# A change to a kernel

A Trainium2 kernel in Tile. Each change is traced through the code before it is run; then its result is given, and at the end why.

## The inputs

From the reference program:

~~~python
kernel_name = 'mk_conv_preact_d4_conv_nhwc32_5b8aab'
~~~

The reference program's inputs, by name, type and shape:

~~~text
x: float32 [1, 256, 256, 32]
L0_conv_ln_gamma: float32 [32]
L0_conv_ln_beta: float32 [32]
L0_conv_Wq: float32 [32, 256]
L0_conv_Wk: float32 [32, 256]
L0_conv_Wv: float32 [32, 256]
L0_conv_Wg: float32 [32, 256]
L0_conv_Wo: float32 [256, 32]
L0_conv_bo: float32 [32]
L3_conv_W_lat: float32 [32, 128]
L3_conv_b_lat: float32 [128]
L3_conv_W_cell: float32 [2, 256, 512]
L3_conv_b_cell: float32 [2, 512]
L3_conv_gn_gamma: float32 [2, 512]
L3_conv_gn_beta: float32 [2, 512]
L3_conv_W_out: float32 [128, 32]
L3_conv_b_out: float32 [32]
~~~

## The kernel

This version passes the check below.

~~~python
from contextlib import ExitStack
import numpy as np
import concourse.bass as bass
import concourse.tile as tile
from concourse import mybir
from concourse.masks import make_identity
from concourse._compat import with_exitstack
F32 = mybir.dt.float32
AF = mybir.ActivationFunctionType
ALU = mybir.AluOpType
AX = mybir.AxisListType
PSUM = bass.MemoryType.PSUM
S = 256
T = 256
C = 32
J = 4
NB = T // J
P = 128
H = 128
L = 2
D = 256
GN_EPS = 1e-5
LN_EPS = 1e-5
SOBEL_EPS = 1e-6
CELL_EPS = 1e-5
K_GN, K_CEN, K_AVG, K_SOBEL = 0, 1, 2, 3
NK = 3 + 10
def _constants():
    eye = np.eye(C)
    group = np.kron(np.ones((J, J)), np.kron(np.eye(C // 2), np.ones((2, 2)))) / (2 * J)
    avg = np.kron(np.eye(J), np.full((C, C), 1.0 / C))
    cen = np.eye(P) - avg
    pool = np.zeros((T, T))
    for w in range(T):
        near = [v for v in (w - 1, w, w + 1) if 0 <= v < T]
        pool[w, near] = 1.0 / len(near)
    diff = np.eye(T, k=-1) - np.eye(T, k=1)
    smooth = np.eye(T, k=-1) + 2 * np.eye(T) + np.eye(T, k=1)
    mats = [group, cen, avg]
    for op in (diff @ pool, smooth @ pool):
        op = op / 12.0
        for out_b, in_b in ((1, 0), (1, 1), (1, 2), (0, 0), (NB - 1, NB - 1)):
            part = op[out_b * J : out_b * J + J, in_b * J : in_b * J + J]
            mats.append(np.kron(part.T, eye))
    return np.ascontiguousarray(np.stack(mats, axis=1).astype(np.float32))
@with_exitstack
def net_kernel(
    ctx: ExitStack,
    tc: tile.TileContext,
    x: bass.AP,
    ln_gamma: bass.AP,
    ln_beta: bass.AP,
    w_v: bass.AP,
    w_g: bass.AP,
    w_o: bass.AP,
    b_o: bass.AP,
    w_lat: bass.AP,
    b_lat: bass.AP,
    w_cell: bass.AP,
    b_cell: bass.AP,
    gn_gamma: bass.AP,
    gn_beta: bass.AP,
    w_out: bass.AP,
    b_out: bass.AP,
    consts: bass.AP,
    out: bass.AP,
):
    nc = tc.nc
    x_nat = x.rearrange("b (h p) w c -> p (b h) w c", p=P)
    out_nat = out.rearrange("b (h p) w c -> p (b h) w c", p=P)
    cp = ctx.enter_context(tc.tile_pool(name="const", bufs=1))
    big = ctx.enter_context(tc.tile_pool(name="big", bufs=1))
    small = ctx.enter_context(tc.tile_pool(name="small", bufs=2))
    second = ExitStack()
    big2 = second.enter_context(tc.tile_pool(name="big2", bufs=1))
    xa = big.tile([P, NB, S], F32, name="xa")
    xb = big2.tile([P, NB, S], F32, name="xb")
    ident = cp.tile([P, P], F32, name="ident")
    make_identity(nc, ident)
    kt = cp.tile([P, NK, P], F32, name="kt")
    nc.scalar.dma_start(out=kt, in_=consts)
    def eps_tile(value, name):
        t = cp.tile([P, 1], F32, name=name)
        nc.gpsimd.memset(t, value)
        return t
    gn_eps = eps_tile(GN_EPS, "gn_eps")
    ln_eps = eps_tile(LN_EPS, "ln_eps")
    sobel_eps = eps_tile(SOBEL_EPS, "sobel_eps")
    def per_channel(v, name):
        t = cp.tile([P, 1], F32, name=name)
        for j in range(J):
            nc.gpsimd.dma_start(out=t[j * C : (j + 1) * C, :], in_=v.rearrange("(c o) -> c o", o=1))
        return t
    gamma4 = per_channel(ln_gamma, "gamma4")
    beta4 = per_channel(ln_beta, "beta4")
    bo4 = per_channel(b_o, "bo4")
    bout4 = per_channel(b_out, "bout4")
    def four_times(w, n, name):
        t = cp.tile([P, n], F32, name=name)
        for j in range(J):
            nc.gpsimd.dma_start(out=t[j * C : (j + 1) * C, :], in_=w)
        return t
    wv4 = four_times(w_v, D, "wv4")
    wg4 = four_times(w_g, D, "wg4")
    wo = cp.tile([P, D // P, C], F32, name="wo")
    nc.gpsimd.dma_start(out=wo, in_=w_o.rearrange("(k p) c -> p k c", p=P))
    NST = NB // 2
    def new_stats():
        return small.tile([P, NST, nc.vector.BN_STATS_DIM], F32, name="stats")
    def group_norm(stats, psum):
        mv = small.tile([P, nc.vector.BN_AGGR_DIM], F32, name="mv")
        nc.vector.bn_aggr(mv, stats)
        pm = psum.tile([P, 1], F32, name="pm", tag="pm", bufs=1)
        nc.tensor.matmul(pm, lhsT=kt[:, K_GN, :], rhs=mv[:, 0:1], start=True, stop=True)
        mean = small.tile([P, 1], F32, name="mean")
        nc.vector.tensor_copy(mean, pm)
        d = small.tile([P, 1], F32, name="d")
        nc.vector.tensor_sub(d, mv[:, 0:1], mean)
        q = small.tile([P, 1], F32, name="q")
        nc.vector.scalar_tensor_tensor(q, d, d, mv[:, 1:2], ALU.mult, ALU.add)
        pv = psum.tile([P, 1], F32, name="pv", tag="pm", bufs=1)
        nc.tensor.matmul(pv, lhsT=kt[:, K_GN, :], rhs=q, start=True, stop=True)
        std = small.tile([P, 1], F32, name="std")
        nc.scalar.activation(std, pv, AF.Sqrt, bias=gn_eps)
        scale = small.tile([P, 1], F32, name="scale")
        nc.vector.reciprocal(scale, std)
        bias = small.tile([P, 1], F32, name="bias")
        nc.vector.scalar_tensor_tensor(bias, mean, -1.0, scale, ALU.mult, ALU.mult)
        return scale, bias
    stats = new_stats()
    WL = 32
    with tc.tile_pool(name="nat", bufs=3) as natp, tc.tile_pool(
        name="ps_in", bufs=4, space=PSUM
    ) as ps_in:
        for w0 in range(0, T, WL):
            nat = natp.tile([P, 2, WL, C], F32, name="nat")
            for h in range(2):
                nc.sync.dma_start(out=nat[:, h], in_=x_nat[:, h, w0 : w0 + WL, :])
            for b2 in range(WL // (2 * J)):
                pt = ps_in.tile([P, 2, 2, P], F32, name="pt")
                for b in range(2):
                    for h in range(2):
                        lo = (b2 * 2 + b) * J
                        nc.tensor.transpose(
                            pt[:, b, h, :],
                            nat[:, h, lo : lo + J, :].rearrange("p w c -> p (w c)"),
                            ident,
                        )
                blk = w0 // J + b2 * 2
                dst = xa[:, blk : blk + 2, :].rearrange("p b s -> p (b s)")
                nc.scalar.copy(dst, pt.rearrange("p b h s -> p (b h s)"))
                nc.vector.bn_stats(stats[:, blk // 2, :], dst)
        gn = group_norm(stats, ps_in)
    KS = NST // 4
    pairs = [(g * KS + ks, g, ks) for ks in range(KS) for g in range(4)]
    def pair(t, k):
        return t[:, 2 * k : 2 * k + 2, :].rearrange("p b s -> p (b s)")
    with tc.tile_pool(name="ln", bufs=4) as lnp:
        avg = lnp.tile([P, KS, KS, J], F32, name="avg", bufs=1)
        nc.gpsimd.memset(avg, 0.0)
        for ks in range(KS):
            nc.gpsimd.tensor_copy(avg[:, ks, ks, :], kt[:, K_AVG, 0:P:C])
        spread = lnp.tile([P, KS * J, C], F32, name="spread", bufs=1)
        for g in range(4):
            rows = slice(g * C, (g + 1) * C)
            nc.gpsimd.tensor_copy(
                spread[rows], ident[rows, rows].unsqueeze(2).to_broadcast([C, KS * J, C])
            )
        rstd = lnp.tile([P, 2 * S], F32, name="rstd", bufs=1)
        with tc.tile_pool(name="ps_ln", bufs=6, space=PSUM) as ps_ln, tc.tile_pool(
            name="ps_var", bufs=1, space=PSUM
        ) as ps_var:
            cen = lnp.tile([P, P], F32, name="cen", bufs=1)
            nc.vector.tensor_scalar(cen, kt[:, K_CEN, :], gn[0], None, ALU.mult)
            pcb = ps_var.tile([P, 1], F32, name="pcb")
            nc.tensor.matmul(pcb, lhsT=kt[:, K_CEN, :], rhs=gn[1], start=True, stop=True)
            cb = lnp.tile([P, 1], F32, name="cb", bufs=1)
            nc.vector.tensor_copy(cb, pcb)
            pvar = ps_var.tile([P, 2 * S], F32, name="pvar")
            sqs = {}
            def variance(k, g, ks):
                nc.tensor.matmul(
                    pvar[g * C : (g + 1) * C, :],
                    lhsT=avg[:, ks].rearrange("p k j -> p (k j)"),
                    rhs=sqs.pop(k),
                    start=ks == 0,
                    stop=ks == KS - 1,
                )
            for i, (k, g, ks) in enumerate(pairs):
                pc = ps_ln.tile([P, 2 * S], F32, name="pc")
                nc.tensor.matmul(pc, lhsT=cen, rhs=pair(xa, k), start=True, stop=True)
                sqs[k] = lnp.tile([P, 2 * S], F32, name="sq", bufs=10)
                nc.scalar.activation(sqs[k], pc, AF.Square, bias=cb)
                nc.vector.tensor_scalar(pair(xb, k), pc, cb, None, ALU.add)
                if g == 3 and ks:
                    for q in pairs[i - 7 : i - 3]:
                        variance(*q)
            for q in pairs[-4:]:
                variance(*q)
            std = lnp.tile([P, 2 * S], F32, name="std", bufs=1)
            nc.scalar.activation(std, pvar, AF.Sqrt, bias=ln_eps)
            nc.vector.reciprocal(rstd, std)
        with tc.tile_pool(name="ps_sp", bufs=8, space=PSUM) as ps_sp:
            for k, g, ks in pairs:
                rows = slice(g * C, (g + 1) * C)
                pb = ps_sp.tile([P, 2 * S], F32, name="pb")
                nc.tensor.matmul(
                    pb,
                    lhsT=spread[rows, ks * J : (ks + 1) * J, :].rearrange("p j c -> p (j c)"),
                    rhs=rstd[rows, :],
                    start=True,
                    stop=True,
                )
                nc.vector.tensor_mul(pair(xb, k), pair(xb, k), pb)
                nc.gpsimd.tensor_scalar(
                    pair(xb, k), pair(xb, k), gamma4, beta4, ALU.mult, ALU.add
                )
    stats = new_stats()
    with tc.tile_pool(name="at", bufs=3) as atp, tc.tile_pool(
        name="ps_g", bufs=4, space=PSUM
    ) as ps_g, tc.tile_pool(name="ps_v", bufs=4, space=PSUM) as ps_v:
        gates, gated = {}, {}
        def inner(w, u, j, ps):
            i, half = divmod(u, 2)
            k = pairs[i][0]
            rows = slice(j * C, (j + 1) * C)
            mn = xb[rows, 2 * k : 2 * k + 2, :].rearrange("p b s -> p (b s)")
            nc.tensor.matmul(
                ps, lhsT=w[rows, half * P : (half + 1) * P], rhs=mn, start=True, stop=True
            )
            return ps
        def gate(u):
            pgs = [
                inner(wg4, u, j, ps_g.tile([P, 2 * S], F32, name="pg")) for j in range(J)
            ]
            for j, pg in enumerate(pgs):
                gates[u, j] = sg = atp.tile([P, 2 * S], F32, name="sg", bufs=8)
                nc.scalar.activation(sg, pg, AF.Sigmoid)
        def value(u):
            pvs = [
                inner(wv4, u, j, ps_v.tile([P, 2 * S], F32, name="pv")) for j in range(J)
            ]
            for j, pv in enumerate(pvs):
                gated[u, j] = o = atp.tile([P, 2 * S], F32, name="o", bufs=17)
                nc.vector.tensor_mul(o, pv, gates.pop((u, j)))
        def project(i):
            po = ps_g.tile([P, 2 * S], F32, name="pg")
            for half in range(2):
                for j in range(J):
                    nc.tensor.matmul(
                        po[j * C : (j + 1) * C, :],
                        lhsT=wo[:, half, :],
                        rhs=gated.pop((2 * i + half, j)),
                        start=half == 0,
                        stop=half == 1,
                    )
            dst = pair(xa, pairs[i][0])
            nc.vector.scalar_tensor_tensor(dst, po, bo4, dst, ALU.add, ALU.add)
            nc.vector.bn_stats(stats[:, i, :], dst)
        with tc.manual_schedule():
            gate(0)
            for i in range(NST):
                value(2 * i)
                gate(2 * i + 1)
                value(2 * i + 1)
                if i + 1 < NST:
                    gate(2 * i + 2)
                if i >= 1:
                    project(i - 1)
            project(NST - 1)
    with tc.tile_pool(name="ps_gn", bufs=1, space=PSUM) as ps_gn:
        gn = group_norm(stats, ps_gn)
    RING = 8
    Q = P // 2
    def sobel_layer(src, dst, scale, bias):
        stats = new_stats()
        stack = ExitStack()
        kp = stack.enter_context(tc.tile_pool(name="sobk", bufs=1))
        sp = stack.enter_context(tc.tile_pool(name="sob", bufs=2))
        ps_s = stack.enter_context(tc.tile_pool(name="ps_s", bufs=3, space=PSUM))
        ps_c = stack.enter_context(tc.tile_pool(name="ps_c", bufs=2, space=PSUM))
        along = [kp.tile([P, RING, S], F32, name="sh"), kp.tile([P, RING, S], F32, name="dh")]
        pps = [kp.tile([P, 2, S + 2], F32, name=f"pp{i}") for i in range(2)]
        for pp in pps:
            nc.gpsimd.memset(pp[:, :, 0 : S + 2 : S + 1], 0.0)
        v = {}
        def flat(t):
            return t.rearrange("p b s -> p (b s)")
        def ring(k):
            b = 2 * k % RING
            return slice(b, b + 2)
        def normalize(k):
            for key, t in (
                ("xp", ps_c.tile([P, 2, S], F32, name="xp")),
                ("xn", sp.tile([P, 2, S], F32, name="xn")),
            ):
                v[key, k] = t
                nc.scalar.activation(
                    flat(t), pair(src, k), AF.Identity, scale=scale, bias=bias
                )
        def twos(k):
            u = v["u", k] = sp.tile([P, 2, S - 1], F32, name="u")
            xn, xp = v.pop(("xn", k)), v["xp", k]
            nc.vector.tensor_add(u, xn[:, :, 0 : S - 1], xp[:, :, 1:S])
        def ends(k):
            nc.scalar.mul(
                pps[k % 2][:, :, 1 : S + 1 : S - 1], v["u", k][:, :, 0 : S - 1 : S - 2], 1.5
            )
        def threes(k):
            u, xp = v.pop(("u", k)), v.pop(("xp", k))
            nc.vector.tensor_add(pps[k % 2][:, :, 2:S], u[:, :, 0 : S - 2], xp[:, :, 2:S])
        def fours(k):
            pp = pps[k % 2]
            w = v["v", k] = sp.tile([P, 2, S + 1], F32, name="v")
            nc.vector.tensor_add(w, pp[:, :, 0 : S + 1], pp[:, :, 1 : S + 2])
        def smooth(k):
            w = v.pop(("v", k))
            nc.gpsimd.tensor_add(along[0][:, ring(k), :], w[:, :, 0:S], w[:, :, 1 : S + 1])
        def difference(k):
            pp = pps[k % 2]
            nc.gpsimd.tensor_sub(along[1][:, ring(k), :], pp[:, :, 0:S], pp[:, :, 2 : S + 2])
        def centre(k, which):
            pg = v["pg", which, k] = ps_s.tile([P, 2, S], F32, name=f"pg{which}")
            k0 = K_SOBEL + 5 * which
            b = 2 * k % RING
            if 0 < k < NST - 1:
                nc.tensor.matmul(
                    flat(pg),
                    lhsT=kt[:, k0 + 1, :],
                    rhs=flat(along[which][:, ring(k), :]),
                    start=True,
                    stop=False,
                )
                return
            for i in range(2):
                m = 3 if 2 * k + i == 0 else 4 if 2 * k + i == NB - 1 else 1
                nc.tensor.matmul(
                    pg[:, i, :],
                    lhsT=kt[:, k0 + m, :],
                    rhs=along[which][:, b + i, :],
                    start=i == 0,
                    stop=False,
                )
        def edges(k, which):
            pg = v["pg", which, k]
            k0 = K_SOBEL + 5 * which
            sides = []
            for m, first, rows, cols in (
                (0, 2 * k - 1, slice(Q, P), slice(0, Q)),
                (2, 2 * k + 1, slice(0, Q), slice(Q, P)),
            ):
                blocks = [(n, n - first) for n in (first, first + 1) if 0 <= n < NB]
                parts = []
                if len(blocks) == 2 and (first + 1) % RING:
                    b = first % RING
                    parts.append((flat(along[which][rows, b : b + 2, :]), flat(pg[cols])))
                else:
                    for n, i in blocks:
                        parts.append((along[which][rows, n % RING, :], pg[cols, i, :]))
                sides.append([(kt[rows, k0 + m, cols], rhs, out) for rhs, out in parts])
            while any(sides):
                for side in sides:
                    if side:
                        w, rhs, out = side.pop(0)
                        nc.tensor.matmul(out, lhsT=w, rhs=rhs, start=False, stop=not side)
        def square(k, which):
            pg = flat(v["pg", which, k])
            sq = pg if which else sp.tile([P, 2 * S], F32, name="sq")
            v["sq", which, k] = sq
            nc.scalar.activation(sq, pg, AF.Square)
        def total(k):
            ss = v["ss", k] = sp.tile([P, 2 * S], F32, name="ss")
            nc.vector.tensor_add(ss, v.pop(("sq", 0, k)), v["sq", 1, k])
        def root(k):
            mag = v["mag", k] = v.pop(("sq", 1, k))
            nc.scalar.activation(mag, v.pop(("ss", k)), AF.Sqrt, bias=sobel_eps)
        def residual(k):
            nc.vector.tensor_add(pair(dst, k), pair(src, k), v.pop(("mag", k)))
        def statistics(k):
            nc.vector.bn_stats(stats[:, k, :], pair(dst, k))
        every = 4.0
        parts = [
            (-1.45, normalize, ()),
            (0.0, twos, ()),
            (0.66, ends, ()),
            (0.66, threes, ()),
            (1.32, fours, ()),
            (1.4, difference, ()),
            (2.05, smooth, ()),
            (2.6 + 4.0, centre, (1,)),
            (3.46 + 4.0, centre, (0,)),
            (0.3 + 8.0, edges, (1,)),
            (1.35 + 8.0, edges, (0,)),
            (1.5 + 8.0, square, (1,)),
            (2.5 + 8.0, square, (0,)),
            (3.2 + 8.0, total, ()),
            (0.0 + 12.0, root, ()),
            (1.98 + 12.0, residual, ()),
            (2.6 + 12.0, statistics, ()),
        ]
        todo = [
            (k * every + when, k, part, args) for k in range(NST) for when, part, args in parts
        ]
        todo.sort(key=lambda e: e[:2])
        with tc.manual_schedule():
            for _, k, part, args in todo:
                part(k, *args)
        stack.close()
        with tc.tile_pool(name="ps_n", bufs=1, space=PSUM) as ps_n:
            return group_norm(stats, ps_n)
    gn = sobel_layer(xa, xb, *gn)
    gn = sobel_layer(xb, xa, *gn)
    second.close()
    lw = ctx.enter_context(tc.tile_pool(name="lw", bufs=1))
    weights, plain = recurrent_weights(
        tc, lw, kt, ident, bout4, gn, w_lat, b_lat, w_cell, b_cell, gn_gamma, gn_beta, w_out
    )
    with tc.If(plain > 0) as arms:
        recurrence(tc, xa, out_nat, ident, weights, True)
    with arms.Else():
        recurrence(tc, xa, out_nat, ident, weights, False)
KX = C + 1
X1 = 64
def recurrent_weights(
    tc, lw, kt, ident, bout4, gn, w_lat, b_lat, w_cell, b_cell, gn_gamma, gn_beta, w_out
):
    nc = tc.nc
    G = 4 * H
    stack = ExitStack()
    tmp = stack.enter_context(tc.tile_pool(name="lwt", bufs=1))
    wc = lw.tile([P, L, 2, G], F32, name="wc")
    for l in range(L):
        nc.scalar.dma_start(out=wc[:, l], in_=w_cell[l].rearrange("(k p) m -> p k m", p=P))
    wm = tmp.tile([P, L * 2 * 4], F32, name="wm")
    wcg = wc.rearrange("p l k (g m) -> p (l k g) m", g=4)
    nc.vector.tensor_reduce(wm, wcg, AX.X, ALU.add)
    nc.vector.tensor_scalar_mul(wm, wm, 1.0 / H)
    for i in range(L * 2 * 4):
        nc.vector.tensor_scalar(wcg[:, i, :], wcg[:, i, :], wm[:, i : i + 1], None, ALU.subtract)
    bc = tmp.tile([KX, L, G], F32, name="bc")
    nc.gpsimd.memset(bc, 0.0)
    nc.scalar.dma_start(out=bc[C : C + 1], in_=b_cell.rearrange("(o l) m -> o l m", o=1))
    bm = tmp.tile([KX, L * 4], F32, name="bm")
    bcg = bc.rearrange("p l (g m) -> p (l g) m", g=4)
    nc.vector.tensor_reduce(bm, bcg, AX.X, ALU.add)
    nc.vector.tensor_scalar_mul(bm, bm, 1.0 / H)
    for i in range(L * 4):
        nc.vector.tensor_scalar(bcg[:, i, :], bcg[:, i, :], bm[:, i : i + 1], None, ALU.subtract)
    lat = tmp.tile([KX, H], F32, name="lat")
    nc.scalar.dma_start(out=lat[0:C, :], in_=w_lat)
    nc.scalar.dma_start(out=lat[C:KX, :], in_=b_lat.rearrange("(o p) -> o p", o=1))
    wout = lw.tile([P, C], F32, name="wout")
    nc.scalar.dma_start(out=wout, in_=w_out)
    gb = tmp.tile([1, 2, L * G], F32, name="gb")
    nc.scalar.dma_start(out=gb[:, 0, :], in_=gn_gamma.rearrange("(o l) m -> o (l m)", o=1))
    nc.scalar.dma_start(out=gb[:, 1, :], in_=gn_beta.rearrange("(o l) m -> o (l m)", o=1))
    off = tmp.tile([1, 2, L * G], F32, name="off")
    nc.vector.tensor_scalar(off[:, 0, :], gb[:, 0, :], 1.0, None, ALU.is_equal)
    nc.vector.tensor_scalar(off[:, 1, :], gb[:, 1, :], 0.0, None, ALU.is_equal)
    least = tmp.tile([1, 1], F32, name="least")
    nc.vector.tensor_reduce(least, off.rearrange("p k m -> p (k m)"), AX.X, ALU.min)
    flag = tmp.tile([1, 1], mybir.dt.int32, name="flag")
    nc.vector.tensor_copy(flag, least)
    plain = nc.values_load(flag, min_val=0, max_val=1)
    gam = lw.tile([P, L, G], F32, name="gam")
    bet = lw.tile([P, L, G], F32, name="bet")
    ones = tmp.tile([1, P], F32, name="ones")
    nc.gpsimd.memset(ones, 1.0)
    fx = lw.tile([P, L, G], F32, name="fx")
    e4 = lw.tile([P, P], F32, name="e4")
    nc.gpsimd.memset(e4, 0.0)
    cst4 = lw.tile([P, 1], F32, name="cst4")
    with tc.tile_pool(name="ps_w", bufs=2, space=PSUM) as ps_w:
        for i, dst in enumerate((gam, bet)):
            for l in range(L):
                pb = ps_w.tile([P, G], F32, name="pb")
                nc.tensor.matmul(
                    pb, lhsT=ones, rhs=gb[:, i, l * G : (l + 1) * G], start=True, stop=True
                )
                nc.scalar.copy(dst[:, l, :], pb)
        latt = tmp.tile([P, KX], F32, name="latt")
        pl = ps_w.tile([P, KX], F32, name="pl", bufs=1)
        nc.tensor.transpose(pl, lat, ident[:KX, :KX])
        nc.scalar.copy(latt, pl)
        lat4 = tmp.tile([P, J, C], F32, name="lat4")
        wout4 = tmp.tile([P, J, C], F32, name="wout4")
        for j in range(J):
            nc.vector.tensor_copy(lat4[:, j, :], latt[:, 0:C])
            nc.vector.tensor_copy(wout4[:, j, :], wout)
        sb = tmp.tile([KX, X1 + KX], F32, name="sb")
        nc.gpsimd.memset(sb, 0.0)
        for m in (0, X1):
            nc.gpsimd.memset(sb[C:KX, m + C : m + KX], 1.0)
            nc.vector.tensor_scalar(sb[0:C, m : m + C], ident[0:C, 0:C], gn[0][0:C], None, ALU.mult)
            nc.vector.tensor_copy(sb[0:C, m + C : m + KX], gn[1][0:C])
        for l in range(L):
            pf = ps_w.tile([KX, G], F32, name="pb")
            nc.tensor.matmul(pf, lhsT=latt, rhs=wc[:, l, 0, :], start=True, stop=True)
            nc.vector.tensor_add(bc[:, l, :], bc[:, l, :], pf)
            pg = ps_w.tile([X1 + KX, G], F32, name="pb")
            nc.tensor.matmul(pg, lhsT=sb, rhs=bc[:, l, :], start=True, stop=True)
            nc.scalar.copy(fx[0 : X1 + KX, l, :], pg)
        pe = ps_w.tile([P, C], F32, name="pe", bufs=1)
        nc.tensor.matmul(
            pe, lhsT=lat4.rearrange("p j c -> p (j c)"), rhs=wout, start=True, stop=True
        )
        for j in range(J):
            rows = slice(j * C, (j + 1) * C)
            nc.vector.tensor_copy(e4[rows, rows], pe[rows, :])
        nc.vector.tensor_add(e4, e4, ident)
        pk = ps_w.tile([P, 1], F32, name="pk", bufs=1)
        nc.tensor.matmul(pk, lhsT=e4, rhs=gn[1], start=True, stop=False)
        nc.tensor.matmul(
            pk,
            lhsT=wout4.rearrange("p j c -> p (j c)"),
            rhs=latt[:, C:KX],
            start=False,
            stop=True,
        )
        nc.vector.tensor_add(cst4, pk, bout4)
        nc.vector.scalar_tensor_tensor(e4, e4, gn[0], ident, ALU.mult, ALU.add)
    stack.close()
    return (wc, fx, gam, bet, e4, cst4, wout), plain
PERIOD = 8.82
PLAN = {
    (0, 0): dict(m=0.0, sq=1.64, rd=2.4, pw=3.16, nz=4.25, sg=5.29, tg=5.72, fc=5.89, ig=6.1, c=6.55),
    (0, 1): dict(m=4.5, sq=6.14, rd=6.81, pw=7.57, nz=8.66, sg=9.61, tg=10.04, fc=10.21, ig=10.51),
    (1, 0): dict(x=10.17, i=11.42, m=12.42, sq=13.58, rd=14.3, pw=15.16, nz=16.47, sg=17.22, tg=17.65),
    (1, 1): dict(x=14.22, i=15.64, m=16.74, sq=17.9, rd=18.71, pw=19.48, nz=20.88, sg=21.63, tg=22.06),
}
PLAN[0, 0].update(th=6.9, h=7.43, T=7.8, e=8.27)
PLAN[0, 1].update(c=10.96, th=11.31, h=11.84, T=12.3, e=12.68)
PLAN[1, 0].update(fc=17.82, ig=18.1, c=18.45, th=19.07, h=19.56, T=20.12, e=20.48)
PLAN[1, 1].update(fc=22.23, ig=22.51, c=22.86, th=23.57, h=23.97, T=24.34, e=24.75)
EMIT = 27.36
def recurrence(tc, xa, out_nat, ident, weights, plain):
    nc = tc.nc
    wc, fx, gam, bet, e4, cst4, wout = weights
    XT = 2
    NX = 3
    ctx = ExitStack()
    kp = ctx.enter_context(tc.tile_pool(name="keep", bufs=1))
    mhalf = kp.tile([P, 4], F32, name="mhalf")
    nc.gpsimd.memset(mhalf, -0.5)
    xts = []
    for i in range(NX):
        xt = kp.tile([P, XT, J, S], F32, name=f"xt{i}")
        for p in (0, X1):
            nc.gpsimd.memset(xt[p + C : p + KX], 1.0)
        xts.append(xt)
    sqs = {}
    for l in range(L):
        for h in range(2):
            sqs[l, h] = kp.tile([P, 4, H + 1], F32, name=f"sq{l}{h}")
            nc.gpsimd.memset(sqs[l, h][:, :, H : H + 1], CELL_EPS)
    up = ctx.enter_context(tc.tile_pool(name="unit", bufs=5))
    sp = ctx.enter_context(tc.tile_pool(name="state", bufs=2))
    hp = ctx.enter_context(tc.tile_pool(name="hid", bufs=10))
    op = ctx.enter_context(tc.tile_pool(name="outp", bufs=2))
    ps_zz = ctx.enter_context(tc.tile_pool(name="ps_zz", bufs=1, space=PSUM))
    ps_h = ctx.enter_context(tc.tile_pool(name="ps_h", bufs=2, space=PSUM))
    ps_x = ctx.enter_context(tc.tile_pool(name="ps_x", bufs=1, space=PSUM))
    v = {}
    todo = []
    def at(when, what, *args):
        todo.append((when, len(todo), what, args))
    def load(k):
        dst = xts[k % NX]
        for p in (0, X1):
            for j in range(J):
                nc.sync.dma_start(
                    out=dst[p : p + C, :, j, :],
                    in_=xa[j * C : (j + 1) * C, k * XT : (k + 1) * XT, :],
                )
    def project(l, h, t):
        if t >= T:
            return
        zz = v["zz", l, h] = ps_zz.tile([P, 4 * H], F32, name=f"zz{l}{h}")
        blk, j = divmod(t, J)
        rows = slice(l * X1, l * X1 + KX)
        x = xts[blk // XT % NX][rows, blk % XT, j, h * P : (h + 1) * P]
        nc.tensor.matmul(zz, lhsT=x, rhs=fx[rows, l, :], start=True, stop=l == 0 and t == 0)
    def one(name, l, h, t):
        seqs = slice(h * P, (h + 1) * P)
        get = lambda k: v[k, l, h]
        gates = lambda x, g: x[:, g * H : (g + 1) * H]
        four = lambda x: x.rearrange("p (g m) -> p g m", g=4)
        if name == "x":
            project(0, 1 - h, t + 1 + h)
            project(1, h, t)
        elif name == "i":
            nc.tensor.matmul(
                get("zz"), lhsT=v["hT", 0, t][:, seqs], rhs=wc[:, l, 0, :], start=False, stop=t == 0
            )
        elif name == "m":
            if t:
                nc.tensor.matmul(
                    get("zz"),
                    lhsT=v["hT", l, t - 1][:, seqs],
                    rhs=wc[:, l, 1, :],
                    start=False,
                    stop=True,
                )
        elif name == "sq":
            nc.scalar.activation(
                sqs[l, h][:, :, 0:H], four(get("zz")), AF.Square, scale=float(H**-0.5)
            )
        elif name == "rd":
            ve = v["ve", l, h] = up.tile([P, 4], F32, name="ve")
            nc.vector.tensor_reduce(ve, sqs[l, h], AX.X, ALU.add)
        elif name == "pw":
            rs = v["rs", l, h] = up.tile([P, 4], F32, name="rs")
            nc.gpsimd.tensor_tensor(rs, get("ve"), mhalf, ALU.pow)
        elif name == "nz":
            zn = v["zn", l, h] = up.tile([P, 4 * H], F32, name="zn")
            if plain:
                nc.vector.tensor_mul(
                    four(zn), four(get("zz")), get("rs").unsqueeze(2).to_broadcast([P, 4, H])
                )
                return
            for g in range(4):
                nc.vector.scalar_tensor_tensor(
                    gates(zn, g),
                    gates(get("zz"), g),
                    get("rs")[:, g : g + 1],
                    gates(gam[:, l, :], g),
                    ALU.mult,
                    ALU.mult,
                )
            nc.vector.tensor_add(zn, zn, bet[:, l, :])
        elif name == "sg":
            ga = v["ga", l, h] = up.tile([P, 4 * H], F32, name="ga")
            nc.scalar.activation(ga[:, 0 : 3 * H], get("zn")[:, 0 : 3 * H], AF.Sigmoid)
        elif name == "tg":
            nc.scalar.activation(gates(get("ga"), 3), gates(get("zn"), 3), AF.Tanh)
        elif name == "ig":
            c = v["cn", l, h] = sp.tile([P, H], F32, name=f"c{l}{h}")
            nc.vector.tensor_mul(c, gates(get("ga"), 0), gates(get("ga"), 3))
        elif name == "fc":
            if t:
                fc = v["fc", l, h] = up.tile([P, H], F32, name="fc")
                nc.gpsimd.tensor_mul(fc, gates(get("ga"), 1), get("c"))
        elif name == "c":
            c = get("cn")
            if t:
                nc.vector.tensor_add(c, c, get("fc"))
            v["c", l, h] = c
        elif name == "th":
            th = v["th", l, h] = up.tile([P, H], F32, name="th")
            nc.scalar.activation(th, get("c"), AF.Tanh)
        elif name == "h":
            hh = v["h", l, h] = up.tile([P, H], F32, name="h")
            nc.vector.tensor_mul(hh, gates(get("ga"), 2), get("th"))
        elif name == "T":
            pt = v["pt", l, h] = ps_h.tile([P, 4 * H], F32, name="pt")
            nc.tensor.transpose(pt[:, 0:P], get("h"), ident)
        elif name == "e":
            if h == 0:
                v["hT", l, t] = hp.tile([P, S], F32, name=f"hT{l}")
            copy = nc.scalar.copy if l else nc.vector.tensor_copy
            copy(v["hT", l, t][:, seqs], get("pt")[:, 0:P])
    def emit(blk, part):
        if part == 0:
            px = v["px"] = ps_x.tile([P, S], F32, name="px")
            nc.tensor.matmul(px, lhsT=e4, rhs=xa[:, blk, :], start=True, stop=False)
        elif part < 1 + L:
            l = part - 1
            for j in range(J):
                nc.tensor.matmul(
                    v["px"][j * C : (j + 1) * C, :],
                    lhsT=wout,
                    rhs=v.pop(("hT", l, blk * J + j)),
                    start=False,
                    stop=l == L - 1,
                )
            if l == L - 1:
                fin = v["fin"] = op.tile([P, S], F32, name="fin")
                nc.scalar.activation(fin, v["px"], AF.Identity, bias=cst4)
        else:
            if blk % 4 == 0:
                v["st"] = op.tile([P, 2, 4, P], F32, name="st")
            st = v["st"]
            pf = ps_x.tile([P, 2, P], F32, name="pf")
            for half in range(2):
                nc.tensor.transpose(pf[:, half, :], v["fin"][:, half * P : (half + 1) * P], ident)
            nc.vector.tensor_copy(st[:, :, blk % 4, :], pf)
            if blk % 4 == 3:
                w0 = (blk - 3) * J
                for half in range(2):
                    nc.sync.dma_start(
                        out=out_nat[:, half, w0 : w0 + 4 * J, :].rearrange("p w c -> p (w c)"),
                        in_=st[:, half].rearrange("p b m -> p (b m)"),
                    )
    for k in range(NB // XT):
        at(((k - NX + 1) * XT * J + 2.0) * PERIOD if k >= NX else -1e6, load, k)
    for h in range(2):
        at(-1e5, project, 0, h, 0)
    at(PLAN[1, 1]["x"] - PERIOD, project, 0, 0, 1)
    for t in range(T):
        for (l, h), ops in PLAN.items():
            for name, when in ops.items():
                at(t * PERIOD + when, one, name, l, h, t)
    for blk in range(NB):
        for part in range(L + 2):
            at((blk * J + J - 1 + part) * PERIOD + EMIT, emit, blk, part)
    todo.sort(key=lambda e: e[:2])
    with tc.manual_schedule():
        for _, _, what, args in todo:
            what(*args)
    ctx.close()
_INS = [
    "x",
    "L0_conv_ln_gamma",
    "L0_conv_ln_beta",
    "L0_conv_Wv",
    "L0_conv_Wg",
    "L0_conv_Wo",
    "L0_conv_bo",
    "L3_conv_W_lat",
    "L3_conv_b_lat",
    "L3_conv_W_cell",
    "L3_conv_b_cell",
    "L3_conv_gn_gamma",
    "L3_conv_gn_beta",
    "L3_conv_W_out",
    "L3_conv_b_out",
]
def kernel(**inputs):
    import concourse.bacc as bacc
    from concourse.bass_utils import run_bass_kernel_spmd
    nc = bacc.Bacc("TRN2", target_bir_lowering=False, num_devices=1)
    arrays, args = {}, []
    named = [(name, np.ascontiguousarray(inputs[name])) for name in _INS]
    for name, a in named + [("consts", _constants())]:
        arrays[f"in_{name}_dram"] = a
        args.append(
            nc.dram_tensor(
                f"in_{name}_dram", a.shape, mybir.dt.from_np(a.dtype), kind="ExternalInput"
            ).ap()
        )
    args.append(nc.dram_tensor("out_dram", (1, S, T, C), F32, kind="ExternalOutput").ap())
    with tile.TileContext(nc) as tc:
        net_kernel(tc, *args)
    r = run_bass_kernel_spmd(nc, [arrays], core_ids=[0])
    return r.results[0]["out_dram"]
~~~

## The check

Each version is built for the chip and then run in the instruction-level simulator with its race detector on. The run must end, and the outputs must be finite and agree with the reference within bounds. A version can fail by a data race, a semaphore race, a deadlock, NaN or inf, wrong values, a read of memory that it has not written, or a refusal by the build. The simulator fills memory that was never written with NaN and refuses most reads of bytes that still belong to an earlier tile. Tile gives a tile its slot at its first write; tiles of one tag take their slots in the order in which the code first writes them, while other ready work may be reordered; a deadlock over slots is found when the kernel is built. The race detector takes semaphore waits and drains, with what follows from them, as order. Queue order serves between TensorE's matmuls and transposes, except in the row-tile case below; on another engine it does not order a compute instruction's write after an earlier compute instruction's read, whatever the distance. It also counts as data races, when nothing orders them, two engines on one PSUM bank and 32-partition quadrant, reads included; two matmuls from different row tiles of one tiling mode into one bank and quadrant; and two Pool instructions in which different Q7 cores both read or both write the same 16 partitions, the cores being counted from each operand's start partition. A wait on an engine's compute instruction covers its earlier compute instructions. Most reads of SBUF or PSUM bytes last written under another tensor's name are refused, padding included.

## Change 1, to the kernel above

~~~diff
--- before.py
+++ after.py
@@ -212,9 +212,14 @@
                     stop=True,
                 )
                 nc.vector.tensor_mul(pair(xb, k), pair(xb, k), pb)
-                nc.gpsimd.tensor_scalar(
-                    pair(xb, k), pair(xb, k), gamma4, beta4, ALU.mult, ALU.add
-                )
+                if g % 2 and ks % 4 < 3:
+                    nc.scalar.activation(
+                        pair(xb, k), pair(xb, k), AF.Identity, scale=gamma4, bias=beta4
+                    )
+                else:
+                    nc.gpsimd.tensor_scalar(
+                        pair(xb, k), pair(xb, k), gamma4, beta4, ALU.mult, ALU.add
+                    )
     stats = new_stats()
     with tc.tile_pool(name="at", bufs=3) as atp, tc.tile_pool(
         name="ps_g", bufs=4, space=PSUM
@@ -229,20 +234,19 @@
                 ps, lhsT=w[rows, half * P : (half + 1) * P], rhs=mn, start=True, stop=True
             )
             return ps
-        def gate(u):
-            pgs = [
-                inner(wg4, u, j, ps_g.tile([P, 2 * S], F32, name="pg")) for j in range(J)
-            ]
-            for j, pg in enumerate(pgs):
-                gates[u, j] = sg = atp.tile([P, 2 * S], F32, name="sg", bufs=8)
+        def together(values, gates_of):
+            pvs = {k: inner(wv4, *k, ps_v.tile([P, 2 * S], F32, name="pv")) for k in values}
+            pgs = {
+                k: inner(wg4, *k, ps_g.tile([P, 2 * S], F32, name="pg"))
+                for k in gates_of
+                if k[0] < 2 * NST
+            }
+            for k, pg in pgs.items():
+                gates[k] = sg = atp.tile([P, 2 * S], F32, name="sg", bufs=8)
                 nc.scalar.activation(sg, pg, AF.Sigmoid)
-        def value(u):
-            pvs = [
-                inner(wv4, u, j, ps_v.tile([P, 2 * S], F32, name="pv")) for j in range(J)
-            ]
-            for j, pv in enumerate(pvs):
-                gated[u, j] = o = atp.tile([P, 2 * S], F32, name="o", bufs=17)
-                nc.vector.tensor_mul(o, pv, gates.pop((u, j)))
+            for k, pv in pvs.items():
+                gated[k] = o = atp.tile([P, 2 * S], F32, name="o", bufs=17)
+                nc.vector.tensor_mul(o, pv, gates.pop(k))
         def project(i):
             po = ps_g.tile([P, 2 * S], F32, name="pg")
             for half in range(2):
@@ -254,20 +258,27 @@
                         start=half == 0,
                         stop=half == 1,
                     )
+            r = atp.tile([P, 2 * S], F32, name="r", bufs=2)
+            nc.scalar.activation(r, po, AF.Identity, bias=bo4)
             dst = pair(xa, pairs[i][0])
-            nc.vector.scalar_tensor_tensor(dst, po, bo4, dst, ALU.add, ALU.add)
-            nc.vector.bn_stats(stats[:, i, :], dst)
+            nc.gpsimd.tensor_add(dst, dst, r)
+        def statistics(i):
+            nc.vector.bn_stats(stats[:, i, :], pair(xa, pairs[i][0]))
         with tc.manual_schedule():
-            gate(0)
+            together((), [(0, j) for j in range(J)])
+            together((), [(1, j) for j in range(2)])
             for i in range(NST):
-                value(2 * i)
-                gate(2 * i + 1)
-                value(2 * i + 1)
-                if i + 1 < NST:
-                    gate(2 * i + 2)
-                if i >= 1:
-                    project(i - 1)
-            project(NST - 1)
+                for u in (2 * i, 2 * i + 1):
+                    if i >= 4 and u % 2:
+                        statistics(i - 4)
+                    together([(u, 0), (u, 1)], [(u + 1, 2), (u + 1, 3)])
+                    together([(u, 2), (u, 3)], [(u + 2, 0), (u + 2, 1)])
+                if i >= 2:
+                    project(i - 2)
+            for i in range(NST - 2, NST):
+                project(i)
+            for i in range(NST - 4, NST):
+                statistics(i)
     with tc.tile_pool(name="ps_gn", bufs=1, space=PSUM) as ps_gn:
         gn = group_norm(stats, ps_gn)
     RING = 8
~~~

### Trace

1. The diff, in order.
 - Layer-norm tail: for odd `g` with `ks % 4 < 3`, the in-place affine on `pair(xb, k)` moves from Pool to ScalarE, with `gamma4` and `beta4` as scale and bias.
 - `gate` and `value` become `together(values, gates_of)`. It touches tags `pv` (4 banks), `pg` (4 banks), `sg` (8 slots) and `o` (17 slots).
 - `project`: `po` is evacuated by ScalarE into a new tile `r` (2 slots), and Pool adds `r` into `xa`.
 - `statistics(i)` becomes a separate call that writes `stats[:, i, :]`.
 - Issue loop: two prologue calls, four `together` calls per trip, `project(i - 2)` at the end of trips with `i >= 2`, then tail calls.

2. Affine hunk. KS = NST // 4 = 8, so `ks` runs 0..7, and ks 3 and 7 stay on Pool. For g=1, ks=0, k=8, ScalarE reads `xb` blocks 16 and 17, just written by `nc.vector.tensor_mul`. Is the scale operand legal? The Trainium skill's ScalarE page allows `[128,1]` pointer operands for scale and bias, and `gamma4` is `[P, 1]`, filled by four DMAs of 32 partitions. Tile tracks the DVE write before the ScalarE read, and the ScalarE write before the later matmul reads. The formula gamma*x + beta is unchanged. This closes.

3. Gate coverage. The prologue makes (0,0..3), then (1,0) and (1,1). Trip i=0, u=0 makes (1,2),(1,3), then (2,0),(2,1). u=1 makes (2,2),(2,3), then (3,0),(3,1). Every `gates.pop(k)` therefore finds its key: (1,2) is made before u=1 consumes it. At u=63, keys (64,*) and (65,*) are filtered by `if k[0] < 2 * NST`, which is 64. At u=62, (63,2),(63,3) are made and (64,*) is dropped. No key is missing.

4. `sg` slots. Six are live after the prologue. Each call adds two (8 live), then its two muls consume two (6 live). Eight slots suffice provided the muls can proceed.

5. PSUM. `pg` 4 plus `pv` 4 is 8 banks, all of them. In the prologue four `pg` tiles are written, the sigmoids free them, and two more follow. Each later call needs two `pv` and two `pg`, freed by their mul and sigmoid. `po` takes a `pg` slot, freed now by `nc.scalar.activation(r, po, ...)`. The counts are fine provided every engine advances.

6. `o` slots. Is a lag of two trips covered by `bufs=17`? The slot of `gated[k]` is freed only after its last reader, the matmul with `rhs=gated.pop((2 * i + half, j))` in `project(i)`.
 - Trip 0 writes (0,0..3) and (1,0..3): 8 live.
 - Trip 1 writes (2,*) and (3,*): 16 live. No project is called, since `if i >= 2` is false.
 - Trip 2, u=4, first `together`: (4,0) takes the 17th slot. (4,1) is the 18th `o` tile and needs a free slot.
 - `project(0)`, the first reader of (0,*) and (1,*), stands after all four `together` calls of trip 2. At that point 24 tiles would be live.
 For comparison, the old loop called `project(i - 1)` after trip i: trip 1 ended at 16 live, `project(0)` freed 8, and trip 2 rose to 16 again. Seventeen held there; the new lag needs 24.

7. Could `project(0)` move ahead of the mul of (4,1)? The block is under `tc.manual_schedule()`, and the calls stand in the order printed. Suppose the engines ran only against their own queues.
 - DVE stops at mul (4,1), waiting on PE's `project(0)`.
 - PE runs on: `pv` for (4,0),(4,1), then (4,2),(4,3). (4,0)'s bank is free after its mul, while (4,1),(4,2),(4,3) hold three banks.
 - At u=5, `pv` (5,0) takes the fourth bank and (5,1) needs a bank that only DVE can free. `project(0)` lies behind it on PE.
 So PE waits on DVE and DVE waits on PE.

8. Could reordering of other ready work break the cycle? `po` carries tag `pg`, and tiles of one tag are first written in code order. When mul (4,1) is stuck, `sg` tiles (4,1),(4,2),(4,3),(5,0),(5,1),(5,2),(5,3) are live, seven of eight. `sg` (6,0) takes the eighth. Then `pg` (6,1),(6,2),(6,3),(7,0) fill all four banks with no `sg` slot to drain into, and (7,1) still precedes `po`. `po` cannot obtain its bank, so the cycle holds even under free reordering of other tags.

9. Does any earlier release shorten this? `gated.pop` occurs only in `project`, and no other line reads an `o` tile. The tag `o` is private to pool `at`, and its `bufs=17` is unchanged by the diff. Nothing frees a slot before `project(0)`.

10. Tile `r`. Two slots of 2048 B add 4096 B. `xa` and `xb` take 131072 B, `sg` 16384, `o` 34816, and constants and small tiles about 11.5 KB. That is about 198 KB in decimal against about 208 KiB, so it fits. `nc.gpsimd.tensor_add(dst, dst, r)` has only SBUF operands, so the rule that GpSimd cannot touch PSUM is respected. `bo4` is a `[P, 1]` bias, and the sum po + bo + x is unchanged.

11. Statistics. `statistics(i - 4)` is called at odd u for i=4..31, covering 0..27, and the tail covers 28..31. `project(j)` is issued at the end of trip j+2, before `statistics(j)` in trip j+4. The tail projects 30 and 31 precede their statistics. All 32 entries are written before `bn_aggr`.

12. Weighing. The affine move, gate order, `r` and statistics all close. The `o` tag does not: the 18th first write is due while all 17 slots hold tiles whose only release lies in `project(0)`, which itself stands behind work needing that write. This depends on counts rather than timing, so it should be met on every schedule and found when slots are assigned at build. The forecast is a slot deadlock.

Verdict before the run: it deadlocks (chance of passing: 3 in 100).

### Result

The version deadlocked.

~~~text
DeadlockException: Deadlock detected!
Tile o_929 (needed by I-930, InstTensorTensor from kernel.py::249) is waiting for a slot of tag 'o' (without tag= or offset=, a tile's tag is its name) of pool 'at' (bufs=17); all of that tag's slots are held by o_799, o_801, o_815, o_817, o_831, o_833, o_847, o_849, o_863, o_865, o_879, o_881, o_895, o_897, o_911, o_913, o_927.
Tile sg_941 (needed by I-942, InstActivation from kernel.py::246) is waiting for a slot of tag 'sg' (without tag= or offset=, a tile's tag is its name) of pool 'at' (bufs=8); all of that tag's slots are held by sg_877, sg_891, sg_893, sg_907, sg_909, sg_923, sg_925, sg_939.
Tile pv_949 (needed by I-950, InstMatmult from kernel.py::233) is waiting for a slot of tag 'pv' (without tag= or offset=, a tile's tag is its name) of pool 'ps_v' (bufs=4); all of that tag's slots are held by pv_917, pv_931, pv_933, pv_947.
If the tiles on a line above must be live at the same time, raise bufs= for their tag or give some of them another tag.
  line 753, in kernel: with tile.TileContext(nc) as tc:
~~~

## Trying a fix

Steps 6 to 8 found this fault. The line for tile `o_929` is the mul of (4,1), the 18th `o` tile against `bufs=17`; `sg_941` and `pv_949` are the queues stopped behind it. Slots must be released by `project(0)` before trip 2 writes its values, so the call moves to the head of the trip.

~~~diff
--- before.py
+++ after.py
@@ -269,4 +269,6 @@
             together((), [(1, j) for j in range(2)])
             for i in range(NST):
+                if i >= 2:
+                    project(i - 2)
                 for u in (2 * i, 2 * i + 1):
                     if i >= 4 and u % 2:
@@ -274,6 +276,4 @@
                     together([(u, 0), (u, 1)], [(u + 1, 2), (u + 1, 3)])
                     together([(u, 2), (u, 3)], [(u + 2, 0), (u + 2, 1)])
-                if i >= 2:
-                    project(i - 2)
             for i in range(NST - 2, NST):
                 project(i)
~~~

Each trip now starts with 16 live `o` tiles, drops to 8 through `project(i - 2)` and ends at 16, within 17. The tail still projects 30 and 31. At the new place six `sg` tiles are live, so pending sigmoids can drain and free a `pg` bank for `po`. Space is unchanged. Pool's adds still precede the statistics. The remaining risk is a race in the ScalarE or Pool moves that the deadlock hid. Chance of passing: 92 in 100.

The patched version passed the check.

The patched version passed: the slot deadlock is gone, and no race showed in the moves to ScalarE and Pool. It was not run on a chip. The patch cures the fault and gives up the projection's place behind trip i's calls: `project(i - 2)` at the head of trip i is the place where the old loop had it, at the end of trip i - 1. The rest of change 1 is kept. "Each trip now starts with 16 live `o` tiles" holds from trip 2; trips 0 and 1 start with 0 and 8. "Slots must be released" overstates: by count `bufs=24` would also hold the peak, though that was not run.

## Why change 1 failed

The deciding rule is that a slot is reused only after its tile's last reader, and that tiles of one tag are first written in code order. It comes from the stated check and the message; the counts come from the code. Before the change, `project(i - 1)` stood ahead of the next trip's value writes, so the release came first; the change put `project(0)` behind all of trip 2's value writes.

On a chip. The build stops while the instructions are being ordered, so no program exists and nothing reaches a chip.

The trace in hindsight. The forecast of the trace was right, and step 6 decided it. Step 7's four held `pv` banks and step 8's eight `sg` tiles agree with the message. Step 12 is wrong that all 17 held tiles have their only release in `project(0)`: it releases the eight of trip 0, while the eight of trip 1 wait for `project(1)` and (4,0) for `project(2)`. The first release still lies in `project(0)`, so the forecast stands. What steps 4 and 5 say of each call does not hold for the last three, whose gates are filtered as step 3 says. The old loop's peak of 16, given in step 6, is also the peak of the patched version. The affine on ScalarE, the gate order and the tile `r` are unchanged in the patched version, so they pass the check together with it. Step 11's statistics lag ran there too, with each `project` call inside the loop ahead of its trip's `together` calls; the later place in step 11 was never run, since the build stopped.

To carry over. When a change moves the consumer that frees a pool tag's slots later in the code, count the tiles of that tag that are first written, and not yet released, before the consumer's new place, and compare the peak with the tag's `bufs`. Here 8 per trip gives 24 against 17, where a release ahead of the trip's writes gives 16.
